# A change to a kernel

A Trainium2 kernel in raw Bass. Each change is traced through the code before it is run; then its result is given, and at the end why.

## The inputs

From the reference program:

~~~python
kernel_name = 'mk_recurrent_d2_jaxref_r8_0a98ec'
~~~

The reference program's inputs, by name, type and shape:

~~~text
L0_attn_x: float32 [4, 512, 256]
L0_attn_wq: float32 [256, 2048]
L0_attn_wk: float32 [256, 512]
L0_attn_wv: float32 [256, 64]
L0_attn_wo: float32 [256, 256]
L0_ffn_w_gate_up: float32 [2048, 256]
L0_ffn_w_proj: float32 [256, 1024]
L1_attn_Wq: float32 [256, 256]
L1_attn_bq: float32 [256]
L1_attn_Wk: float32 [256, 256]
L1_attn_bk: float32 [256]
L1_attn_Wv: float32 [256, 256]
L1_attn_bv: float32 [256]
L1_attn_Wo: float32 [256, 256]
L1_attn_bo: float32 [256]
L1_ffn_W0: float32 [1024, 256]
L1_ffn_bias0: float32 [1024]
L1_ffn_W1: float32 [256, 1024]
L1_ffn_bias1: float32 [256]
~~~

## The kernel

This version passes the check below. Parts that the changes do not touch are left out, as marked.

~~~python
import numpy as np
import concourse.bass as bass
from concourse import mybir
from contextlib import ExitStack
F32 = mybir.dt.float32
F32R = mybir.dt.float32r
BF16 = mybir.dt.bfloat16
F16 = mybir.dt.float16
ALU = mybir.AluOpType
ACT = mybir.ActivationFunctionType
AX = mybir.AxisListType
P = 128
B, SEQ, DIM = 4, 512, 256
TT = SEQ // P
DC = DIM // P
EPS = 1e-5
NH, NKV, DQK, DV = 16, 4, 128, 16
REP = NH // NKV
WIN, FRONT = 64, 32
SCALE0 = 1.0 / float(np.sqrt(np.float32(DQK)))
QT = 32
NT = P // QT
SPAN = WIN + QT
NWIN = (TT - 1) * NT
MASKED = -1e30
SLOT = 32
DVE1 = DV + 1
HID = 1024
HC = HID // P
GS = 64
EPS_RMS = float(np.finfo(np.float32).eps)
HD = 16
GH = 4
NG = NH // GH
# ... lines 35 to 48 stand in the diff
    def __init__(self, sem, per):
        self.sem, self.per = sem, per
    def at(self, b, count):
        return b * self.per + count
def misc_jobs(b):
    jobs = []
    for s in range(NKV * TT):
        jobs += [("rope", r) for r in rope_at(s)] + ffn_at(b, s) + ([("ot", 0)] if s == OT_UNIT else [])
        if b == 0 and s in TURN_UNITS:
            jobs += [("wt", 2 * TURN_UNITS.index(s) + k) for k in range(2)]
    jobs += [("proj", 0), ("proj", 1), ("ot", 1), ("wo0", 0), ("wo0", 1), ("proj", 2), ("proj", 3)]
    jobs += [("xh", 0), ("wo0", 2), ("wo0", 3), ("xh", 1), ("v1", 0)] + [("qk", j) for j in range(4)] + [("v1", 1)]
    jobs += [("dup", i) for i in range(HC)] + [("mt", 0)] + [("down", t) for t in range(TT)]
    jobs += [("mt", g) for g in range(1, NG)]
    return jobs
def misc_order():
    front = [("xt", 0, c) for c in range(DC)] + [("rope", r) for r in range(5)]
    order = [(0, name) for name in front + [("v0",)]]
    for b in range(B):
        following = [(b + 1, name) for name in front] if b + 1 < B else []
        order += [(b, name) for name in misc_jobs(b)] + following + [(b, ("wo1", t)) for t in range(TT)]
        order += [(b + 1, ("v0",))] if b + 1 < B else []
    return order
PLACED = {"xt": (2, 0), "xh": (3, 0), "qk": (1, 2, 3, 4), "v1": (5, 0), "dup": (2, 2, 2, 2, 3, 4, 2, 3), "down": (4, 1, 2, 3), "mt": (2, 2, 3, 2)}
LENT = {("rope", 1): 3, ("rope", 2): 4, ("wo1", 1): 3, ("wo1", 2): 4, ("wo1", 3): 5, ("proj", 2): 4, ("proj", 3): 5, ("wo0", 2): 0, ("wo0", 3): 6}
def misc_banks(order):
    bank, turn = {}, 0
    for b, name in order:
        if name[0] in PLACED:
            bank[b, name] = PLACED[name[0]][name[-1] % len(PLACED[name[0]])]
            if name == ("xt", 0, 0):
                turn = 1
        elif name in LENT:
            bank[b, name] = LENT[name]
        else:
            bank[b, name] = turn % 3
            turn += 1
    before, last = {}, {}
    for job in order:
        before[job] = last.get(bank[job])
        last[bank[job]] = job
    return bank, before
OT_UNIT = NKV * TT - 1
FFN_FIRST = [0, 0, 0, 2, 1, 1, 2, 2, 2, 1, 1, 1, 1, 2, 0, 0]
PREPARED = {1: 2, 3: 3, 6: 4, 8: 5}
TERN_FIRST = {0: 1, 3: 2, 5: 3, 8: 4, 10: 5}
TERN_SECOND = {1: 1, 4: 2, 6: 3, 9: 4, 11: 5}
SPLIT_AT = {13: ((0, 0),), 14: ((0, 1), (1, 0)), 15: ((1, 1),)}
TURN_UNITS = (2, 7, 12)
FFN_LATER = [0, 0, 2, 2, 0, 0, 2, 2, 0, 0, 2, 2, 2, 1, 1, 0]
def ffn_at(b, s):
    per_unit = FFN_LATER if b else FFN_FIRST
    n = sum(per_unit[:s])
    return [(("gate", "up")[k % 2], k // 2) for k in range(n, n + per_unit[s])]
def rope_at(s):
    g, t = s // TT, s % TT
    if g + 1 >= NKV:
        return []
    return [5 * (g + 1) + i for i in ((0, 1), (2, 3), (4,), ())[t]]
def build(nc, A, out):
    ctx = ExitStack()
    with ctx:
        def sb(name, shape, dt=F32):
            return ctx.enter_context(nc.sbuf_tensor(name, shape, dt))
        def sem(name):
            return ctx.enter_context(nc.semaphore(name))
        def sig(name, per):
            return Signal(sem(name), per)
        wrope = sb("wrope", [P, 5, DC, DQK])
        wv_sb = sb("wv_sb", [P, DC, NKV * DV])
        wo0_sb = sb("wo0_sb", [P, 2, DIM])
        wguT = sb("wguT", [P, DC, 2 * HID], F32R)
        wpT = sb("wpT", [P, HC, DIM])
        w1q_sb = sb("w1q_sb", [P, DC, DIM])
        w1k_sb = sb("w1k_sb", [P, DC, DIM])
        w1v_sb = sb("w1v_sb", [P, DC, DIM])
        wo1_sb = sb("wo1_sb", [P, 2, DIM])
        w0T = sb("w0T", [P, 3, DC, HID], BF16)
        w1T = sb("w1T", [P, 3, HC, DIM], BF16)
        bqk_sb = sb("bqk_sb", [P, 7])
        b0_sb = sb("b0_sb", [P, HC])
        bv_bc = sb("bv_bc", [P, DIM])
        bo_bc = sb("bo_bc", [P, DIM])
        b1_bc = sb("b1_bc", [P, DIM])
        cos_sb = sb("cos_sb", [P, SEQ])
        sin_sb = sb("sin_sb", [P, SEQ])
        mask_first = sb("mask_first", [P, NT, P])
        mask_rest = sb("mask_rest", [P, P])
        ident = sb("ident", [P, P])
        identb = sb("identb", [P, P], BF16)
        ones1 = sb("ones1", [P, 1])
        warm = sb("warm", [P, 1])
        X = sb("X", [P, 2, TT, DIM])
        xnT = sb("xnT", [P, DC, SEQ])
        xnT_hi = sb("xnT_hi", [P, DC, SEQ], F32R)
        xnT_lo = sb("xnT_lo", [P, DC, SEQ], F32R)
        stats = sb("stats", [P, TT, 6])
        meanvar = sb("meanvar", [P, TT, 2])
        rstd = sb("rstd", [P, TT])
        newton = sb("newton", [P, 3, TT])
        H = sb("H", [P, HC, SEQ])
        th = sb("th", [P, 2, SEQ])
        H16 = H[:, :, :].bitcast(F16)
        V0 = sb("V0", [P, TT, NKV * DVE1])
        VW = sb("VW", [P, NWIN, NKV * DVE1])
        V1 = sb("V1", [P, TT, NH, DVE1])
        o_turned = sb("o_turned", [P, SEQ])
# ... lines 156 to 160 left out
        mx1 = sb("mx1", [P, 2, 4 * GH])
        nm1 = sb("nm1", [P, 2, 4 * GH])
# ... lines 163 to 188 left out
        Tn = cut(4096, 2, HD, GH * (S16 // 2))
# ... lines 190 to 194 left out
        mr = cut(6656, 2, P)[0:4 * GH].bitcast(F32R)
# ... lines 196 to 224 left out
        at = {job: n for n, job in enumerate(order)}
        bank_of, before = misc_banks(order)
# ... lines 227 to 231 left out
        def scores_bank(m):
            return first_ring[m % 6] if m < FIRST else s_ring[(m - FIRST) % 3]
        def scores_column(m):
            i = m % (4 * GH)
            hp, t = (i % GH // 2, i // GH) if m < FIRST else (i // 8, i // 2 % 4)
# ... lines 237 to 239 left out
        def turned_bank(n):
            if n < WIDE_FROM:
                return t_ring[ring_slot(n) % 4]
            return last_ring[(n - WIDE_FROM) % 6]
        misc_full = sem("misc_full")
        L0S, L1S = NKV * TT, 4 * NH
# ... lines 246 to 301 left out
        mx1_done = sig("mx1_done", 4 * NH)
# ... lines 303 to 305 left out
        p1_ready = sig("p1_ready", 4 * NH)
# ... lines 307 to 316 left out
        def released(name):
            kind, n = name[0], name[-1]
            return {
                "xt": lambda: [(xlo_ready, n + 1)],
                "xh": lambda: [(xnT_ready, DC + n + 1)],
# ... lines 322 to 329 left out
                "qk": lambda: [(lo_ready, n + 1)] + ([((qf_ready, kf_ready)[n], 1)] if n < 2 else []),
                "v1": lambda: [(v1_ready, n + 1)],
                "dup": lambda: [(gelu_done, n + 1)],
                "mt": lambda: [(mrlo_ready, n + 1)],
                "down": lambda: [(e_ready, n + 1)],
# ... lines 335 to 357 left out
        def deal(eng, b, g, pars):
            half = g // 2
            eng.wait_ge(spilled[half].sem, spilled[half].at(b, N_SPILL * 16))
            for par in pars:
                for dup in range(2):
                    rows = slice(par * HALF + dup * 2 * HD, par * HALF + (dup + 1) * 2 * HD)
                    for dst, which in ((Qp, 0), (Kp, 1 + dup)):
# ... lines 365 to 373 left out
        def _(sp):
# ... lines 375 to 448 left out
            for b in range(B):
# ... lines 450 to 473 left out
                for g in range(1, NG):
                    if g >= 2:
                        sp.wait_ge(t_full.sem, t_full.at(b, L0T + 4 * GH * (g - 1)))
# ... lines 477 to 553 left out
        def _(act):
# ... lines 555 to 596 left out
            def xnT_half(b, h):
                misc_wait(act, b, ("xh", h))
                src = misc(b, ("xh", h))[:, :].rearrange("p (c n) -> p c n", c=DC)
                nc.scalar.activation(xnT[:, :, h * 256:(h + 1) * 256], src, ACT.Copy).then_inc(xnT_ready.sem, 1)
            def xnT_copies(b):
                for c in range(DC):
                    name = ("xt", 0, c)
# ... lines 604 to 606 left out
                for c in range(DC):
                    nc.scalar.activation(xnT_hi[:, c, :], misc(b, ("xt", 0, c))[:, :], ACT.Copy)\
# ... lines 609 to 643 left out
            def high_part(b, j):
                misc_wait(act, b, ("qk", j))
                src = misc(b, ("qk", j))[:, :]
# ... lines 647 to 652 left out
            def first_queries(b):
                src = misc(b, ("qk", 0))[:, :].rearrange("p (q s) -> p q s", s=S16)
# ... lines 655 to 662 left out
            for b in range(B):
# ... lines 664 to 703 left out
                for i in range(HC):
                    if i == DEAL_GELU:
                        deal(act, b, 1, range(1, 2))
                    misc_wait(act, b, ("dup", i))
                    nc.scalar.activation(H16[:, i, 0:SEQ], misc(b, ("dup", i))[:, :], ACT.Gelu,
                                         bias=b0_sb[:, i:i + 1]).then_inc(gelu_done.sem, 1)
                def max_high(g):
                    misc_wait(act, b, ("mt", g))
                    nc.scalar.activation(mr[:, 0, :], misc(b, ("mt", g))[0:4 * GH, 0:P], ACT.Copy)\
# ... lines 713 to 725 left out
                for g in range(NG):
                    for i in range(4 * GH):
                        n = 4 * GH * g + i
                        act.wait_ge(t_full.sem, t_full.at(b, L0T + n + 1))
                        nc.scalar.activation(P1[:, n % 8, :], turned_bank(n)[:, :], ACT.Exp, scale=SCALE1)\
                            .then_inc(p1_ready.sem, 1)
# ... lines 732 to 736 left out
        def _(pe):
# ... lines 738 to 750 left out
            def turn_rows(b):
                for c in range(DC):
                    name = ("xt", 0, c)
# ... lines 754 to 760 left out
            def turn_half(b, h):
                name = ("xh", h)
# ... lines 763 to 788 left out
            def scores0(b, u):
# ... lines 790 to 796 left out
                elif b:
                    pe.wait_ge(mx1_done.sem, mx1_done.at(b, 0))
                    pe.wait_ge(p1_ready.sem, p1_ready.at(b, 0))
# ... lines 800 to 805 left out
            def turn_probs0(b, u):
# ... lines 807 to 809 left out
                elif b:
                    pe.wait_ge(p1_ready.sem, p1_ready.at(b, 0))
# ... lines 812 to 853 left out
            for b in range(B):
# ... lines 855 to 919 left out
                def qk_half(j, h):
                    w = (w1q_sb, w1k_sb)[j % 2]
                    if h == 0:
                        misc_take(pe, b, ("qk", j))
                    cols = slice(h * 256, (h + 1) * 256)
                    for c in range(DC):
                        mm = nc.tensor.matmul(misc(b, ("qk", j))[:, cols], w[:, c, (j // 2) * P:(j // 2 + 1) * P],
                                              xnT[:, c, cols], start=(c == 0), stop=(c == DC - 1))
                    if h == 1:
                        misc_done(mm, ("qk", j))
                def values1(j, t):
                    if t == 0:
                        misc_take(pe, b, ("v1", j))
                    tok = (2 * j + t) * P
                    for c in range(DC):
                        mm = nc.tensor.matmul(misc(b, ("v1", j))[:, t * DIM:(t + 1) * DIM],
                                              xnT[:, c, tok:tok + P], w1v_sb[:, c, :],
                                              start=(c == 0), stop=(c == DC - 1))
                    if t == 1:
                        misc_done(mm, ("v1", j))
                pe.wait_ge(xnT_ready.sem, xnT_ready.at(b, DC + 1))
                for j in range(4):
                    qk_half(j, 0)
                values1(0, 0)
                turn_half(b, 1)
                values1(0, 1)
                pe.wait_ge(xnT_ready.sem, xnT_ready.at(b, DC + 2))
                for j in range(4):
                    qk_half(j, 1)
                values1(1, 0)
                values1(1, 1)
                if b == 0:
                    pe.wait_ge(f_part, 4)
                    pe.wait_ge(f_part_act, 4)
                def up1_job(i):
                    name = ("dup", i)
                    misc_take(pe, b, name)
                    if i == 0:
                        pe.wait_ge(x16_ready.sem, x16_ready.at(b, DC))
                    elif i == 4:
                        pe.wait_ge(mx1_done.sem, mx1_done.at(b, 11))
                    elif i == 5:
                        pe.wait_ge(mx1_done.sem, mx1_done.at(b, 12))
                    for n, (k, c) in enumerate((k, c) for k in range(3) for c in range(DC)):
                        mm = nc.tensor.matmul(misc(b, name)[:, :], w0T[:, k, c, i * P:(i + 1) * P],
                                              x16[:, c, :], start=(n == 0), stop=(n == 3 * DC - 1))
                    misc_done(mm, name)
                def scores_first(m):
                    h, t = m % GH, m // GH
                    if m >= 6:
                        pe.wait_ge(mx1_done.sem, mx1_done.at(b, m - 5))
                    elif m >= 4:
                        pe.wait_ge(lo_ready.sem, lo_ready.at(b, m - 1))
                    elif m == 3:
                        pe.wait_ge(v1_ready.sem, v1_ready.at(b, 2))
                    elif m == 2:
                        pe.wait_ge(lo_ready.sem, lo_ready.at(b, 1))
                    elif m == 0:
                        pe.wait_ge(v1_ready.sem, v1_ready.at(b, 1))
                    if m == 0:
                        pe.wait_ge(qf_ready.sem, qf_ready.at(b, 1))
                        pe.wait_ge(kf_ready.sem, kf_ready.at(b, 1))
                    rows = slice(h * ROWS, (h + 1) * ROWS)
                    nc.tensor.matmul(scores_bank(m)[:, :], Q_first[rows, t * P:(t + 1) * P], K_first[rows, :],
                                     start=True, stop=True).then_inc(s_full.sem, 1)
                def scores1(m):
                    g, i = m // (4 * GH), m % (4 * GH)
                    hp, t, par = i // 8, i // 2 % 4, i % 2
                    pe.wait_ge(mx1_done.sem, mx1_done.at(b, m - 2 if m >= FIRST + 2 else m - 3))
                    rows = slice(par * HALF, (par + 1) * HALF)
                    nc.tensor.matmul(scores_bank(m)[:, :], Qp[rows, 2 * g + hp, t * P:(t + 1) * P],
                                     Kp[rows, 2 * g + hp, :], start=True, stop=True)\
                        .then_inc(s_full.sem, 1)
                def scores_ahead(m):
                    if m % (4 * GH) == 0:
                        g = m // (4 * GH)
                        pe.wait_ge(dealt[g].sem, dealt[g].at(b, N_DEAL * 16))
                    scores1(m)
                    scores1(m + 1)
                def turn_max(g):
# ... lines 1000 to 1006 stand in the diff
                    keys = slice(k * P, (k + 1) * P)
                    for par in range(2):
                        n = 4 * GH * g + GH * k + 2 * hp + par
                        slot = ring_slot(n) - 4
                        if n >= WIDE_FROM + 6:
                            pe.wait_ge(p1_ready.sem, p1_ready.at(b, n - 5))
                        elif n >= WIDE_FROM:
                            k3, in_t = divmod(n - WIDE_FROM, 2)
                            if in_t:
                                pe.wait_ge(p1_ready.sem, p1_ready.at(b, WIDE_FROM - 2 + k3))
                            else:
                                pe.wait_ge(mx1_done.sem, mx1_done.at(b, 4 * NH - 2 + k3))
                        elif slot < 0:
                            pe.wait_ge(e_ready.sem, e_ready.at(b, n + 1))
                        elif slot == MT_SLOTS[0]:
                            pe.wait_ge(mrlo_ready.sem, mrlo_ready.at(b, 2))
                        elif slot == MT_SLOTS[1] + 1:
                            pe.wait_ge(mrlo_ready.sem, mrlo_ready.at(b, 3))
                        else:
                            earlier = slot - (slot > MT_SLOTS[0]) - (slot > MT_SLOTS[1] + 1)
                            pe.wait_ge(p1_ready.sem, p1_ready.at(b, earlier + 1))
                        rows = slice(par * HALF, (par + 1) * HALF)
                        nc.tensor.matmul(turned_bank(n)[:, :], Kp[rows, 2 * g + hp, keys], Qp[rows, 2 * g + hp, :],
                                         start=True, stop=False)
                    for par in range(2):
                        n = 4 * GH * g + GH * k + 2 * hp + par
                        rows = slice(par * HALF, (par + 1) * HALF)
                        nc.tensor.matmul(turned_bank(n)[:, :], mones[rows, :], mrow[g % 2][rows, hp, :],
                                         start=False, stop=True).then_inc(t_full.sem, 1)
                def attend1(g, k):
                    pe.wait_ge(p1_ready.sem, p1_ready.at(b, 4 * GH * g + GH * (k + 1)))
                    if k == 0:
                        pe.wait_ge(o_step.sem, o_step.at(b, 3 * (NKV + g - 1) + 1))
                    for h in range(GH):
                        n = 4 * GH * g + GH * k + h
                        mm = nc.tensor.matmul(o_bank[h * SLOT:h * SLOT + DVE1, :], V1[:, k, GH * g + h, :],
                                              P1[:, n % 8, :], start=(k == 0), stop=(k == TT - 1))
                    if k == TT - 1:
                        mm.then_inc(o_full.sem, 1)
                def down(t):
                    name = ("down", t)
                    misc_take(pe, b, name)
                    if t == 1:
                        pe.wait_ge(mx1_done.sem, mx1_done.at(b, FIRST))
                    for n in range(3 * HC):
                        i, part = n // 3, n % 3
                        if t == 0 and part == 0:
                            pe.wait_ge(gelu_done.sem, gelu_done.at(b, i + 1))
                        mm = nc.tensor.matmul(misc(b, name)[:, 0:DIM], H16[:, i, t * P:(t + 1) * P],
                                              w1T[:, part, i, :], start=(n == 0), stop=(n == 3 * HC - 1))
                    misc_done(mm, name)
                for t in range(TT):
                    for h in range(GH):
                        scores_first(GH * t + h)
                    up1_job(t)
                up1_job(4)
                up1_job(5)
                scores_ahead(FIRST)
                up1_job(6)
                scores_ahead(FIRST + 2)
                up1_job(7)
                turn_max(0)
                if b == 0:
                    pe.wait_ge(f_part_pool, 4)
# ... lines 1071 to 1077 stand in the diff
                    for k in range(TT):
                        for hp in range(2):
                            n = 4 * GH * g + GH * k + 2 * hp
                            scores_turned(g, k, hp)
                            if n + LEAD < 4 * NH:
                                scores_ahead(n + LEAD)
                            if (k, hp) == (1, 0) and g + 1 < NG:
                                turn_max(g + 1)
                        if k or g:
                            attend1(g if k else g - 1, (k - 1) % TT)
                if b + 1 < B:
                    turn_rows(b + 1)
                attend1(NG - 1, TT - 1)
                if b + 1 < B:
                    front(b + 1)
                pe.wait_ge(y_ready.sem, y_ready.at(b, 2))
                for t in range(TT):
                    rows = slice(t * P, (t + 1) * P)
                    token_rows(b, ("wo1", t), lambda c: Y[:, c, rows], lambda c: wo1_sb[:, c, :], 2)
                if b + 1 < B:
                    values0(b + 1)
        @block.vector
        def _(dve):
            nc.vector.memset(mones[:, :].bitcast(F32), 0.0).then_inc(const_set, 1)
            dve.wait_ge(const_set, 1)
            for par in range(2):
                nc.vector.memset(mones[par * HALF:par * HALF + 2, :].bitcast(F32), 1.0).then_inc(const_set, 1)
            nc.vector.memset(ones1[:, :], 1.0).then_inc(const_set, 1)
            nc.vector.memset(V0[:, :, :].rearrange("p t (g d) -> p t g d", d=DVE1)[:, :, :, DV:DVE1], 1.0)\
                .then_inc(const_set, 1)
            nc.vector.memset(V1[:, :, :, HD:DVE1], 1.0).then_inc(const_set, 1)
            nc.vector.memset(o_bank[:, :], 0.0).then_inc(const_set, 1)
            def scales(n):
                i = TERN_ORDER[n]
                dve.wait_ge(tern_act, 3 * n + 3)
                nc.vector.tensor_reduce(tsum[i], grouped(tern_a[n % 2]), AX.X, ALU.add).then_inc(tern_scaled, 1)
                dve.wait_ge(tern_scaled, 3 * n + 1)
                nc.vector.tensor_scalar(tscl[i], tsum[i], 1.0 / GS, 1e-8, ALU.mult, ALU.max).then_inc(tern_scaled, 1)
                dve.wait_ge(tern_scaled, 3 * n + 2)
                nc.vector.tensor_scalar(tthr[i], tscl[i], 257.0 / 512.0, None, ALU.mult).then_inc(tern_scaled, 1)
                dve.wait_ge(tern_scaled, 3 * n + 3)
            def quantise(n, k):
                i, w, a, s = TERN_ORDER[n], tern_w[n % 2], tern_a[n % 2], tern_s[n % 2]
                if k:
                    dve.wait_ge(tern_step, 4 * n + k)
                if k == 0:
                    op = nc.vector.tensor_tensor(grouped(a), grouped(a), spread(tthr[i]), ALU.is_gt)
                elif k == 1:
                    op = nc.vector.tensor_tensor(a, a, s, ALU.mult)
                elif k == 2:
                    op = nc.vector.tensor_tensor(grouped(a), grouped(a), spread(tscl[i]), ALU.mult)
                elif k == 3:
                    op = nc.vector.tensor_tensor(a, a, w, ALU.subtract)
                else:
                    op = nc.vector.tensor_tensor(tern_q[:, i * PIECE:(i + 1) * PIECE], w, a, ALU.add)
                op.then_inc(tern_ready if k == 4 else tern_step, 1)
            def split_ffn1(n, k):
                parts = ffn1_parts(n)
                dve.wait_ge(f_part_act, 2 * n + k + 1)
                if k == 1:
                    dve.wait_ge(f_part, 2 * n + 1)
                nc.vector.tensor_tensor((fraw[n], parts[:, 2, :])[k], fraw[n], parts[:, k, :], ALU.subtract)\
                    .then_inc(f_part, 1)
            def rsqrt(src, scale, eps, signal, b, base, tiles=slice(0, TT)):
                v, h, a = (newton[:, n, tiles] for n in range(3))
                y, ints = rstd[:, tiles], lambda ap: ap.bitcast(mybir.dt.int32)
                chain = [
                    lambda: nc.vector.tensor_scalar(v, src, scale, eps, ALU.mult, ALU.add),
                    lambda: nc.vector.tensor_scalar(h, v, -0.5, None, ALU.mult),
                    lambda: nc.vector.tensor_scalar(ints(y), ints(v), 1, None, ALU.arith_shift_right),
                    lambda: nc.vector.tensor_scalar(ints(y), ints(y), -1.0, float(0x5F3759DF), ALU.mult, ALU.add),
                ] + 3 * [
                    lambda: nc.vector.tensor_tensor(a, y, y, ALU.mult),
                    lambda: nc.vector.tensor_tensor(a, a, h, ALU.mult),
                    lambda: nc.vector.scalar_tensor_tensor(out=y, in0=a, scalar=1.5, in1=y,
                                                           op0=ALU.add, op1=ALU.mult),
                ]
                assert len(chain) == RSQRT
                for n, link in enumerate(chain):
                    link().then_inc(signal.sem, 1)
# ... lines 1158 to 1181 left out
            def low_rows(b):
                for c in range(DC):
                    misc_wait(dve, b, ("xt", 0, c))
                    dve.wait_ge(xhi_ready.sem, xhi_ready.at(b, c + 1))
                    nc.vector.tensor_tensor(xnT_lo[:, c, :], misc(b, ("xt", 0, c))[:, :], xnT_hi[:, c, :],
# ... lines 1187 to 1238 left out
            def outputs1(b, g):
                v = turn_outputs(b, NKV + g)[:, :, 0:HD].rearrange("p (k s) d -> p k s d", k=2)
                dst = Tn[:, :, :, g * 8:(g + 1) * 8].rearrange("p k d s -> p k s d")
                r = rden[:, :].rearrange("p (k s) -> p k s", k=2).unsqueeze(3)\
                    .broadcast_to([P, 2, S16 // 2, HD])
                nc.vector.tensor_tensor(dst, v, r, ALU.mult).then_inc(o_step.sem, 1)
# ... lines 1245 to 1268 left out
            for b in range(B):
# ... lines 1270 to 1296 left out
                    if t == 0:
                        rsqrt(src[:, DIM:DIM + TT], 1.0 / HID, 4 * EPS_RMS, fr_step, b, 0)
                    nc.vector.tensor_scalar(F[:, t, :], src[:, 0:DIM], rstd[:, t:t + 1], None, ALU.mult)\
                        .then_inc(f_ready.sem, 1)
                def gated_attention(t):
                    misc_wait(dve, b, ("wo0", t))
                    dve.wait_ge(g_ready.sem, g_ready.at(b, t + 1))
                    nc.vector.tensor_tensor(F[:, t, :], misc(b, ("wo0", t))[:, 0:DIM], TE0[:, t, :], ALU.mult)\
                        .then_inc(sg_step.sem, 1)
                    add_residual(b, t, t + 1, x1_ready)
                for h in range(2):
                    pair = (2 * h, 2 * h + 1)
                    for t in pair:
                        gated_ffn(t)
                    for t in pair:
                        gate_of(b, 0, t, F[:, t, :])
                    for t in pair:
                        gated_attention(t)
                    base = 2 * TT + RSQRT + h * (TT + RSQRT)
                    for t in pair:
                        row_stats(b, 1, t)
                    dve.wait_ge(ln_step.sem, ln_step.at(b, base + 2))
                    norm(b, 1, pair, base)
                def half_rows(h):
                    cols = slice(h * 256, (h + 1) * 256)
                    dve.wait_ge(xnT_ready.sem, xnT_ready.at(b, DC + h + 1))
                    nc.vector.tensor_copy(x16[:, :, cols], xnT[:, :, cols]).then_inc(x16_ready.sem, 1)
                def values1(j):
                    misc_wait(dve, b, ("v1", j))
                    src = misc(b, ("v1", j))[:, :].rearrange("p (t h d) -> p t h d", t=2, d=HD)
                    bias = bv_bc[:, :].rearrange("p (h d) -> p h d", d=HD).unsqueeze(1)\
                        .broadcast_to([P, 2, NH, HD])
                    nc.vector.tensor_tensor(V1[:, 2 * j:2 * j + 2, :, 0:HD], src, bias, ALU.add)\
                        .then_inc(v1_ready.sem, 1)
                def low_part(j):
                    misc_wait(dve, b, ("qk", j))
                    dve.wait_ge(hi_ready.sem, hi_ready.at(b, j + 1))
                    src, (hi, lo) = misc(b, ("qk", j))[:, :], (stage[j // 2][:, j % 2, part, :] for part in range(2))
                    if j % 2 == 0:
                        src = src.rearrange("p (q s) -> p q s", s=S16)
                        hi = hi.rearrange("p (s q) -> p q s", s=S16)
                        lo = lo.rearrange("p (s q) -> p q s", s=S16)
                    nc.vector.scalar_tensor_tensor(out=lo, in0=src, scalar=bqk_sb[:, j:j + 1], in1=hi,
                                                   op0=ALU.add, op1=ALU.subtract)\
                        .then_inc(lo_ready.sem, 1)
                half_rows(0)
                values1(0)
                half_rows(1)
                def first_keys():
                    nc.vector.tensor_scalar(K_first, misc(b, ("qk", 1))[:, :], bqk_sb[:, 4:5], bqk_sb[:, 6:7],
                                            ALU.mult, ALU.add).then_inc(kf_ready.sem, 1)
                misc_wait(dve, b, ("qk", 1))
                first_keys()
                dve.wait_ge(qf_ready.sem, qf_ready.at(b, 1))
                low_part(0)
                low_part(1)
                values1(1)
                low_part(2)
                low_part(3)
                def maximum(m):
                    g, i = m // (4 * GH), m % (4 * GH)
                    column = scores_column(m)
                    dve.wait_ge(s_full.sem, s_full.at(b, L0S + m + 1))
                    nc.vector.tensor_reduce(mx1[:, g % 2, column:column + 1], scores_bank(m)[:, :], AX.X, ALU.max)\
                        .then_inc(mx1_done.sem, 1)
                def negate_max(g):
                    dve.wait_ge(mx1_done.sem, mx1_done.at(b, 4 * GH * (g + 1)))
                    nc.vector.tensor_scalar(nm1[:, g % 2, :], mx1[:, g % 2, :], -1.0, None, ALU.mult)\
                        .then_inc(nm1_ready.sem, 1)
                def max_low(g):
                    misc_wait(dve, b, ("mt", g))
                    dve.wait_ge(mrhi_ready.sem, mrhi_ready.at(b, g + 1))
                    nc.vector.tensor_tensor(mr[:, 1, :], misc(b, ("mt", g))[0:4 * GH, 0:P], mr[:, 0, :],
                                            ALU.subtract).then_inc(mrlo_ready.sem, 1)
                def ffn_rows(t):
                    misc_wait(dve, b, ("down", t))
                    nc.vector.tensor_tensor(e16[:, t, 0:DIM], misc(b, ("down", t))[:, 0:DIM], b1_bc[:, :],
                                            ALU.add).then_inc(e_ready.sem, 1)
                for m in range(4 * NH):
                    maximum(m)
                    g, i = m // (4 * GH), m % (4 * GH)
                    if i == 15:
# ... lines 1379 to 1385 stand in the diff
                    if m in GATES:
                        t = GATES.index(m)
                        gate_of(b, 1, t, e16[:, t, 0:DIM])
                max_low(NG - 1)
                if b + 1 < B:
                    first_norm(b + 1)
                outputs1(b, NG - 2)
                outputs1(b, NG - 1)
                dve.wait_ge(o_step.sem, o_step.at(b, 3 * (NKV + NG)))
                for k in range(2):
                    nc.vector.transpose(Y[:, k, :], Tn[:, k, :, :].rearrange("p d c -> p (d c)"))\
                        .then_inc(y_ready.sem, 1)
                dve.wait_ge(g_ready.sem, g_ready.at(b, 2 * TT))
                def gated_output(t):
                    misc_wait(dve, b, ("wo1", t))
                    dve.wait_ge(biased.sem, biased.at(b, t + 1))
                    nc.vector.scalar_tensor_tensor(out=F[:, t, :], in0=misc(b, ("wo1", t))[:, 0:DIM], scalar=0.5,
                                                   in1=TE1[:, t, :], op0=ALU.mult, op1=ALU.mult)\
                        .then_inc(sg_step.sem, 1)
                if b + 1 < B:
                    low_rows(b + 1)
                    for r in range(5):
                        times_cos(b + 1, r)
                        if r:
                            times_sin(b + 1, r - 1)
                    gated_output(0)
                    times_sin(b + 1, 4)
                else:
                    gated_output(0)
                for t in range(1, TT):
                    gated_output(t)
                if b + 1 < B:
                    values0(b + 1)
def constants():
    inv = 1.0 / 10000.0 ** (np.arange(0, DQK, 2)[:DQK // 2].astype(np.float32) / DQK)
    ang = np.outer(np.arange(SEQ, dtype=np.float32), inv)
    c, s = np.cos(ang).astype(np.float32).T, np.sin(ang).astype(np.float32).T
    i, j = np.arange(P)[:, None], np.arange(P)[None, :]
    first = ((j <= i) & (j > i - WIN)) | ((j < FRONT) & (j <= i - WIN))
    first = np.tile(first.reshape(NT, 1, QT, P), (1, REP, 1, 1)).reshape(NT, P, P).transpose(1, 0, 2)
    q, w = np.tile(np.arange(QT), REP)[:, None], np.arange(SPAN)[None, :]
    rest = np.concatenate([(w <= q + WIN) & (w > q), np.ones((P, FRONT), bool)], axis=1)
    return {
        "cos": np.concatenate([c, c]), "sin": np.concatenate([-s, s]),
        "mask_first": np.where(first, 0.0, MASKED).astype(np.float32),
        "mask_rest": np.where(rest, 0.0, MASKED).astype(np.float32),
        "ident": np.eye(P, dtype=np.float32),
    }
def kernel(L0_attn_x, L0_attn_wq, L0_attn_wk, L0_attn_wv, L0_attn_wo, L0_ffn_w_gate_up, L0_ffn_w_proj,
           L1_attn_Wq, L1_attn_bq, L1_attn_Wk, L1_attn_bk, L1_attn_Wv, L1_attn_bv, L1_attn_Wo, L1_attn_bo,
           L1_ffn_W0, L1_ffn_bias0, L1_ffn_W1, L1_ffn_bias1):
    import concourse.bacc as bacc
    import ml_dtypes
    from concourse.bass_utils import run_bass_kernel_spmd
    def halves(w):
        return np.asarray(w).reshape(DIM, -1, DQK // 2, 2).transpose(1, 0, 3, 2).reshape(-1, DIM, DQK)
    rope_weights = np.concatenate([halves(L0_attn_wk)[:, None],
                                   halves(L0_attn_wq).reshape(NKV, REP, DIM, DQK)], axis=1)
    rope_weights = rope_weights.reshape(5 * NKV, DIM, DQK)
    wo1 = np.asarray(L1_attn_Wo).reshape(2, S16 // 2, NG, GH, DIM).transpose(0, 3, 2, 1, 4)
    def dealt(v):
        v = np.asarray(v)
        return np.swapaxes(v.reshape(*v.shape[:-1], 2, 2, GH, HD), -3, -2).reshape(v.shape)
    bq, bk = (dealt(v).reshape(2, P) for v in (L1_attn_bq, L1_attn_bk))
    own = np.arange(P) // HD % 2 == 0
    data = {
        "x": L0_attn_x, "wrope": rope_weights, "wv": L0_attn_wv,
        "wo0": L0_attn_wo, "wgu": L0_ffn_w_gate_up, "wp": L0_ffn_w_proj,
        "w1q": dealt(L1_attn_Wq), "w1k": dealt(L1_attn_Wk), "w1v": L1_attn_Wv, "wo1": wo1.reshape(DIM, DIM),
        "w0T": np.asarray(L1_ffn_W0).T, "w1T": np.asarray(L1_ffn_W1).T,
        "bqk": np.stack([bq[0], bk[0], bq[1], bk[1], own, np.where(own, bq[0], 0), np.where(own, bk[0], 0)],
                        axis=1).astype(np.float32),
        "b0": np.asarray(L1_ffn_bias0).reshape(HC, P).T,
        "bv": L1_attn_bv, "bo": L1_attn_bo, "b1": L1_ffn_bias1,
        "identb": np.eye(P, dtype=ml_dtypes.bfloat16), **constants(),
    }
    nc = bacc.Bacc("TRN2", target_bir_lowering=False, num_devices=1)
    arrays, A = {}, {}
    for name, a in data.items():
        a = np.ascontiguousarray(a)
        arrays["in_" + name] = a
        A[name] = nc.dram_tensor("in_" + name, a.shape, mybir.dt.from_np(a.dtype), kind="ExternalInput").ap()
    out = nc.dram_tensor("out", (B, SEQ, DIM), F32, kind="ExternalOutput").ap()
    build(nc, A, out)
    result = run_bass_kernel_spmd(nc, [arrays], core_ids=[0])
    return result.results[0]["out"]
~~~

## The check

Each version is built for the chip and then run in the instruction-level simulator with its race detector on. The run must end, and the outputs must be finite and agree with the reference within bounds. A version can fail by a data race, a semaphore race, a deadlock, NaN or inf, wrong values, a read of memory that it has not written, or a refusal by the build. The simulator fills memory that was never written with NaN and refuses most reads of bytes that still belong to an earlier tile.

## Change 1, to the kernel above

~~~diff
--- before.py
+++ after.py
@@ -35,14 +35,14 @@
 SCALE1 = 1.0 / float(np.sqrt(HD))
 HALF = 4 * HD
 NPAIR = NH // 2
-LEAD = 4 * GH + 12
+LEAD = 4 * GH + 20
 WIDE_FROM = 4 * NH - LEAD
 N_SPILL, N_DEAL = 4, 8
 FIRST = 4 * GH
 MT_SLOTS = (6, 6 + 4 * GH)
 ROWS = 2 * HD
 DEAL_GELU = 2
-FFN_ROWS, GATES = (19, 21, 23, 25), (24, 26, 29, 33)
+FFN_ROWS, GATES = (19, 23, 27, 31), (22, 26, 30, 34)
 RSQRT = 13
 S16 = SEQ // 32
 class Signal:
@@ -1000,7 +1000,7 @@
                     pe.wait_ge(nm1_ready.sem, nm1_ready.at(b, g + 1))
                     misc_take(pe, b, ("mt", g))
                     if g:
-                        pe.wait_ge(p1_ready.sem, p1_ready.at(b, (3, 19, 33)[g - 1]))
+                        pe.wait_ge(p1_ready.sem, p1_ready.at(b, (3, 19, WIDE_FROM - 3)[g - 1]))
                     misc_done(nc.tensor.transpose(misc(b, ("mt", g))[0:4 * GH, 0:P], nm1[:, g % 2, :],
                                                   ident[:, :]), ("mt", g))
                 def scores_turned(g, k, hp):
@@ -1071,7 +1071,8 @@
                     pe.wait_ge(f_part_act, 2 * N_F)
                 for t in range(TT):
                     down(t)
-                    scores_ahead(FIRST + 4 + 2 * t)
+                    scores_ahead(FIRST + 4 + 4 * t)
+                    scores_ahead(FIRST + 6 + 4 * t)
                 pe.wait_ge(dealt[0].sem, dealt[0].at(b, N_DEAL * 16))
                 for g in range(NG):
                     pe.wait_ge(m_loaded[g % 2].sem, m_loaded[g % 2].at(b, 64 * (g // 2) + 64))
@@ -1379,7 +1380,7 @@
                         negate_max(g)
                     if i == 15 and g >= 2:
                         outputs1(b, g - 2)
-                    if m == FIRST + 5 or i == 2 and g >= 2:
+                    if m == FIRST + 5 or i == 10 and g >= 2:
                         max_low(g - 1)
                     if m in FFN_ROWS:
                         ffn_rows(FFN_ROWS.index(m))
~~~

### Trace

1. The hunks in order.
 - `LEAD` goes from 28 to 36, so `WIDE_FROM` (64 - LEAD) goes from 36 to 28. This touches `turned_bank`, the waits in `scores_turned`, and `n + LEAD` in the score loop.
 - `FFN_ROWS` and `GATES` move DVE work to other values of m.
 - `turn_max(3)` waits on `WIDE_FROM - 3` = 25 instead of 33 (bank 2).
 - Each `down(t)` is followed by two `scores_ahead` calls instead of one.
 - `max_low(g-1)` for g>=2 moves from i==2 to i==10, that is m=42 and m=58.

2. Are all scores issued once? Before the loop come 0..15, 16..19, then t=0: 20..23, t=1: 24..27, t=2: 28..31, t=3: 32..35. The loop starts at 0+36=36 and ends at n=26 with 62, 63. The count closes.

3. DVE rows. `ffn_rows` 0..3 follow maxima 19, 23, 27, 31. PE issues down 0 before score 20, down 1 after 23, down 2 after 27 and down 3 after 31. Each gate (22, 26, 30, 34) follows its row. There is no cycle here.

4. Ring slots. The waits imply ring slots 6 and 23 belong to mt 1 and mt 2. The last narrow tiles n=24..27 have slots 26..29, or 2,3,0,1 modulo 4, the same residues as the old 32..35. Bank 2's last narrow user is n=24, so p1 count 25 = `WIDE_FROM - 3` is exact. Wide tiles 28, 30, 32 wait for mx1 62, 63, 64, and 29, 31, 33 wait for p1 26, 27, 28. Tile 34 waits for p1 29, the reader of tile 28. These close.

5. Moved `max_low`. Tile n=9 (slot 13-3-4=6) waits `mrlo_ready` 2, produced after maximum 42. Scores 42 and 43 go out at n=6, and mt 1 at n=4. Tile n=25 waits for 3, after maximum 58. Score 58 goes out at n=22 and mt 2 at n=20. Those two waits form no cycle by themselves.

6. Can DVE keep up with a lead of 36? The untouched line is `if i == 15 and g >= 2: outputs1(b, g - 2)`. At m=47, DVE calls `outputs1(b, 0)` before maximum 48. It takes `turn_outputs(b, NKV + 0)`, the outputs of group 0. The body of `turn_outputs` is left out. Its data come from `o_bank`, which is complete only when `attend1(0, 3)` does `mm.then_inc(o_full.sem, 1)`. A correct read of group 0 must wait for that.

7. Where does PE issue `attend1(0, 3)`? The call is `attend1(g if k else g - 1, (k - 1) % TT)`. It falls at g=1, k=0, after both hp, so after n=16 and n=18 with their `scores_ahead(n + LEAD)`.
 - Before the change: n=18 gives scores 46 and 47. `scores1(47)` waits mx1 45. DVE can reach maximum 47 without `outputs1`.
 - After the change: n=18 gives scores 54 and 55, and they must precede the attend on the in-order PE stream.

8. The wait in `scores1` is `mx1_done.at(b, m - 2 ...)`. The trips:
 - n=10: scores 46, 47 wait 44, 45. Met.
 - n=12: scores 48, 49 wait 46, 47. Score 48 also waits `dealt[3]`, whose issuing lines are left out.
 - n=14: score 50 waits 48, met by maximum 47. Score 51 waits 49, which needs maximum 48.

 DVE has finished m=47 and `negate_max(2)` and stands in `outputs1(b, 0)`. Maximum 48 comes after it in DVE order. So PE stands at score 51 waiting for DVE, and DVE waits for an `o_full` increment that PE issues only after n=18. Does another engine raise `mx1_done`? Its increment is printed only in `maximum`, and DVE alone computes it. The Trainium skill's VectorE FIFO queue description gives no way past the blocked instruction.

9. Could the block be avoided if `turn_outputs` waited for less? It would then read `o_bank` before group 0's last accumulation, so a sound passing kernel cannot do that. The printed `attend1(1, 0)` also waits `o_step` for group 0's evacuation, so PE and DVE share exactly this handshake. The old lead of 28 places scores 46 and 47 just before the attend, which fits the limit.

10. Remaining place: bank 0 at the end of a batch. The waits place bank 0 at position 4 of the last ring. Its last user moves from n=58 to n=62. `turn_rows(b + 1)` writes `("xt", 0, 1)` in bank 0 before the last attend, when the preceding attend has proved only p1 count 60. Its own waits are left out, so an overlap with the exponential of tile 62 is possible but unproven. The run does not get that far.

11. Weighing. The cycle in step 8 arises in batch 0 on every schedule, well before the possible bank 0 race. PE waits at score 51 for maximum 48, DVE waits at m=47 for group 0's output. The run is expected to hang, resting only on the evacuation's wait for `o_full`.

Verdict before the run: it deadlocks (chance of passing: 3 in 100).

### Result

The version deadlocked.

~~~text
DeadlockException: Deadlock detected!
simulate(): machine quiescent with 35 timeline(s) still parked — deadlock:
  core 0 I-1639: parked on SemWait { wait: SyncWait { sync_type: semaphore, id: 102, ant_name: Some("t_full"), wait_mode: sem_ge_imm, wait_value: Some(33), wait_reg: None }, receive_overhead_ns: 8 }
  core 0 I-179: parked on SemWait { wait: SyncWait { sync_type: semaphore, id: 178, ant_name: Some("mrhi_ready"), wait_mode: sem_ge_imm, wait_value: Some(3), wait_reg: None }, receive_overhead_ns: 0 }
[cut]
~~~

## Trying a fix

Step 8 found it. `t_full` 33 is tile 16's count (16 + 17), so PE stopped after tile 15, at score 51; `mrhi_ready` 3 is group 2's maximum. The message is cut. `outputs1(b, 0)` must follow score 55. Step 10's bank 0 overlap needs tile 62's exponential awaited.

~~~diff
--- before.py
+++ after.py
@@ -1088,4 +1088,5 @@
                             attend1(g if k else g - 1, (k - 1) % TT)
                 if b + 1 < B:
+                    pe.wait_ge(p1_ready.sem, p1_ready.at(b, 4 * NH - 1))
                     turn_rows(b + 1)
                 attend1(NG - 1, TT - 1)
@@ -1379,6 +1380,6 @@
                     if i == 15:
                         negate_max(g)
-                    if i == 15 and g >= 2:
-                        outputs1(b, g - 2)
+                    if m in (LEAD + 19, 4 * NH - 1):
+                        outputs1(b, int(m > LEAD + 19))
                     if m == FIRST + 5 or i == 10 and g >= 2:
                         max_low(g - 1)
~~~

Group 0's output now follows maximum 55, whose score PE issues just before `attend1(0, 3)`. It also precedes maximum 58, and `attend1(1, 0)` needs it only after scores 58 and 59. Group 1 stays at 63. The wait for count 63 covers tile 62 in bank 0. It could stall if left-out Activation lines need the next batch's rows before that exponential, which is unlikely. Left-out scratch overlays remain a smaller risk. Chance of passing: 82 in 100.

The patched version passed the check.

The run confirms the patch as a whole, in the simulator only. Moving `outputs1(b, 0)` cures the wait cycle. "must follow score 55" is too narrow: score 55 waits for 53 maxima, so any place from after maximum 52 to after maximum 59 serves. The 16 in "(16 + 17)" and the need for the count-63 wait guess at left-out lines. That wait, untested alone, also holds back the bank 2 transpose; before the bank 0 one would do.

## Why change 1 failed

The rule comes from the code's own order: a call put between DVE's maxima may await only a PE event whose earlier scores need no later maximum. The old lead of 28 kept it. With that lead, only scores up to 47 preceded `attend1(0, 3)`, and score 47 needs 45 maxima, all done before the call at m=47. A chip would hang too: VectorE's queue is strict FIFO and matmuls run in program order.

The trace in hindsight. The forecast was right, and steps 7 and 8 decided it. Step 6 rested on the left-out body of `turn_outputs`. The printed message lines name neither `o_full` nor `mx1_done`, so the two waits of the cycle are inferred from where PE stopped and from the pass once the call was moved.

Step 5 has one false derivation, "slot 13-3-4=6". For n=9 the ring slot must be 10, since the code only subtracts 4. The result 6 stands.

Step 10's place for bank 0 can be recounted from printed waits: `scores_first(3)` awaits the second `v1` job, which `PLACED` puts in bank 0. Its doubt, `("xt", 0, 1)` against tile 62's exponential, was never run alone. The patched version awaits that exponential first, so its pass does not show whether the overlap would have failed.

To carry over. When a lead between in-order engines grows, list every producer instruction now issued before the event that a consumer's inserted call awaits. Check that the consumer can serve their waits before it reaches that call.
